# A change to a kernel

A Trainium2 kernel in raw Bass. Each change is traced through the code before it is run; then its result is given, and at the end why.

## The kernel

This version passes the check below. Parts that the changes do not touch are left out, as marked.

~~~python
import concourse.bass as bass
from concourse import mybir
from contextlib import ExitStack
F32 = mybir.dt.float32
F32R = mybir.dt.float32r
F16 = mybir.dt.float16
I32 = mybir.dt.int32
U32 = mybir.dt.uint32
ALU = mybir.AluOpType
ACT = mybir.ActivationFunctionType
AX = mybir.AxisListType
class Tally:
    def __init__(self, sem):
        self.sem, self.n, self.off = sem, 0, 0
    def mark(self, ins):
        ins.then_inc(self.sem, 1)
        self.n += 1
        return self.n + self.off
    def now(self):
        return self.n + self.off
def window_regs(eng, win, NW, at, G):
    first = eng.value_load(win[0:1, bass.ds(at, 1)], min_val=0, max_val=G - 1)
    number = eng.value_load(win[0:1, bass.ds(NW + at, 1)], min_val=1, max_val=G)
    before = eng.value_load(win[0:1, bass.ds(2 * NW + at, 1)], min_val=0, max_val=NW * G)
    return first, number, before
def program(nc, x, src, dst, rel, ln_w, w_rel, w_root, conv_b, wo, rw, rb, w1, b1, w2, b2, sw1, sb1, sw2, sb2, out):
    N, D = x.shape
    E = src.shape[0]
    R, _, F = w_rel.shape
    NE, _, HID = w1.shape
    NS = sw1.shape[0]
    NX = NE + NS
    P = 128
    T = -(-N // P)
    rows = [min(P, N - t * P) for t in range(T)]
    KD = D // P
    KH = HID // P
    NP = 628
    NL = NP // 2
    CE = 125
    CG = 4
    EG = CG * CE
    G = E // EG
    assert G * EG == E
    KEYS = R * N
    WK = 126
    WD = WK // R
    NW = -(-KEYS // WK)
    ND = NW * WD
    NSRC = N + 1
    NSL = NSRC // 2
    FK = 96
    KF = -(-F // FK)
    frows = [min(FK, F - k * FK) for k in range(KF)]
    DH = D // 2
    ctx = ExitStack()
    with ctx:
        def sb(name, shape, dt=F32):
            return ctx.enter_context(nc.sbuf_tensor(name, shape, dt))
        def sem(name):
            return ctx.enter_context(nc.semaphore(name))
        xt = sb("xt", [P, 2, KD, NP], F32R)
        y_acc = sb("y_acc", [P, T, D])
        ident = sb("ident", [P, P])
        W_REL, W_ROOT, W_O = R * KD * F, KD * F, KF * D
        UNIT = KD * HID
        assert UNIT == KH * D
        arena_r = sb("arena_r", [P, 8 * UNIT + 4 * KH * NP], F32R)
        at = 0
        def cut(n):
            nonlocal at
            at += n
            return arena_r[:, at - n:at]
        rel_hl = [cut(W_REL).rearrange("p (r k f) -> p r k f", r=R, k=KD) for _ in range(2)]
        root_hl = [cut(W_ROOT).rearrange("p (k f) -> p k f", k=KD) for _ in range(2)]
# ... lines 76 to 78 left out
        at = 0
# ... lines 80 to 85 left out
        dst_i, rel_i = (big[0:G, 5 * D + i * EG:5 * D + (i + 1) * EG].bitcast(I32) for i in range(2))
        assert 5 * D + 2 * EG <= big.shape[1]
        lnw_row = big[:, 4 * D:5 * D]
        a_t = big[:, 0:T * R * ND].rearrange("p (s r d) -> p s r d", s=T, r=R)
        wb = big[:, 0:NX * NP].rearrange("p (e n) -> p e n", e=NX)
        SLOT = KD * F
        raw = sb("raw", [P, 2 * SLOT])
        slot = [raw[:, i * SLOT:(i + 1) * SLOT] for i in range(2)]
        h_at = {0: SLOT - 2 * R * F, 1: SLOT - R * F, 2: 0, 3: SLOT, 4: R * F}
        assert T == len(h_at) and 4 * R * F <= SLOT and SLOT - 2 * R * F >= D
        h_rel = [raw[:, h_at[t]:h_at[t] + R * F].rearrange("p (r f) -> p r f", r=R) for t in range(T)]
        cnt_sb = [raw[0:WK, 2 * SLOT - (u + 1) * NSRC:2 * SLOT - u * NSRC] for u in range(2)]
        assert R * F + 2 * NSRC <= SLOT
        work = sb("work", [P, 2 * D])
        src_i = work[0:G, 0:EG].bitcast(I32)
        key_f = work[0:G, EG:2 * EG]
        src_f = work[0:G, 2 * EG:3 * EG]
        key_hot = [work[0:CE, c * (WK // 2):(c + 1) * (WK // 2)].bitcast(F16) for c in range(CG)]
        hot_at = CG * WK // 2
        src_hot = [work[0:CE, hot_at + c * NSL:hot_at + (c + 1) * NSL].bitcast(F16) for c in range(CG)]
        assert hot_at + CG * NSL <= 2 * D
        x3 = [work[:, i * D:(i + 1) * D] for i in range(2)]
        g_sb = [work[:, i * NP:(i + 1) * NP] for i in range(2)]
        late = sb("late", [P, D])
        iota = late[:, 0:NW * WK // 2].bitcast(F16)
        b2_sb = late[0:NX, :]
        mid = sb("mid", [P, 3 * F])
        z_sb, m_sb, e_sb = (mid[:, i * F:(i + 1) * F] for i in range(3))
        w_t = mid[0:NX, 0:NP]
        key_t = mid[0:CE, 0:CG * G].rearrange("p (j g) -> p j g", j=CG)
        src_t = mid[0:CE, CG * G:2 * CG * G].rearrange("p (j g) -> p j g", j=CG)
        diag = mid[0:WK, 2 * CG * G:2 * CG * G + WK]
        g_t = mid[0:2 * NE, 0:NP]
        bias_row = sb("bias_row", [P, F])
        rw_sb = sb("rw_sb", [P, KD, NE])
        rw_hl = sb("rw_hl", [P, KD, 2, NE], F32R)
        ident_r = sb("ident_r", [P, P], F32R)
        w_hl = sb("w_hl", [P, 2, T, NX], F32R)
        rb_row = sb("rb_row", [P, NE])
        b1_rows = sb("b1_rows", [NX * KH, P])
        b1_t = sb("b1_t", [P, NX * KH])
        zeros = sb("zeros", [1, NSL + 1], F16)
        st = sb("st", [P, 2, 6])
        mv = sb("mv", [P, T, 2])
        rstd = sb("rstd", [P, T])
        minus_half = sb("minus_half", [P, 1])
        rstd_1 = sb("rstd_1", [P, T])
        nmr = sb("nmr", [P, T])
# ... lines 134 to 137 left out
        first_key = sb("first_key", [NW, 1])
        last_key = sb("last_key", [NW, 1])
        down, up, act_a, act_b = (late[0:NW, D - (i + 1) * G:D - i * G] for i in range(4))
        rng = sb("rng", [NW, 4])
        tri = sb("tri", [NW, NW])
        win = sb("win", [1, 3 * NW], I32)
        cnt = sb("cnt", [WK, 2])
        inv = sb("inv", [WK, 2])
        gate = sb("gate", [P, T, NE])
        top = sb("top", [P, T, 8])
        top_i = sb("top_i", [P, T, 8], U32)
        top_f = sb("top_f", [P, T, 2])
        gd = sb("gd", [P, T])
        ge = sb("ge", [P, T])
# ... lines 152 to 156 left out
        ps = [ctx.enter_context(nc.psum_tensor(f"ps{i}", [P, 2, 512], F32)) for i in range(4)]
        def ps_rows(n):
            return ps[n % 2 if n < T else 1][:, :, :].rearrange("p a (b c) -> p (a b) c", c=P)
# ... lines 160 to 167 left out
        s_hi = sem("s_hi")
        s_lo = sem("s_lo")
        s_v = sem("s_v")
# ... lines 171 to 183 left out
        s_xr = sem("s_xr")
        s_xhi = sem("s_xhi")
        s_xlo = sem("s_xlo")
        s_hot = [sem(f"s_hot{u}") for u in range(2)]
        s_used = [sem(f"s_used{u}") for u in range(2)]
        s_c = sem("s_c")
        s_cs = sem("s_cs")
        s_dg = sem("s_dg")
        s_ct = sem("s_ct")
        s_at = sem("s_at")
        s_h = sem("s_h")
        s_hs = sem("s_hs")
        s_agg = sem("s_agg")
        s_m = sem("s_m")
        s_e = sem("s_e")
        s_y = sem("s_y")
        s_yt = sem("s_yt")
        s_yhi = sem("s_yhi")
        s_ylo = sem("s_ylo")
        s_o = sem("s_o")
        s_x2 = sem("s_xtwo")
# ... lines 205 to 227 left out
        NG = 5
        NPAIR = NX // 2
        NRP = NE // 2
        def unit(pair, u):
            return NG + 4 * pair + u
        def w_slot(u):
            return (NG + u) % 2
        block = ctx.enter_context(nc.Block())
        @block.sync
        def _(sp):
            def load_x(t):
                sp.dma_start(y_acc[0:rows[t], t, :], x[t * P:t * P + rows[t], :]).then_inc(s_x[t], 16)
            def raw_free(n):
                if not isinstance(n, int) or n >= 2:
                    sp.wait_ge(s_lo, n - 1)
            load_x(0)
            load_x(1)
            sp.dma_start(lnw_row, ln_w.rearrange("(a n) -> a n", a=1).to_broadcast([P, D])).then_inc(s_lnw, 16)
            for t in range(2, T):
                load_x(t)
            for n in range(R):
                sp.dma_start(slot[n].rearrange("p (k f) -> p k f", k=KD),
                             w_rel[n].rearrange("(k p) f -> p k f", p=P)).then_inc(s_raw[n], 16)
            sp.dma_start(bias_row[:, :], conv_b.rearrange("(a n) -> a n", a=1).to_broadcast([P, F])).then_inc(s_lnw, 16)
            raw_free(2)
            sp.dma_start(slot[0].rearrange("p (k f) -> p k f", k=KD),
# ... lines 254 to 259 left out
            sp.dma_start(rw_sb[:, :, :], rw.rearrange("(k p) e -> p k e", p=P)).then_inc(s_small, 16)
            sp.dma_start(rb_row[:, :], rb.rearrange("(a n) -> a n", a=1).to_broadcast([P, NE])).then_inc(s_small, 16)
            sp.wait_ge(s_c, NW)
            sp.dma_start(b2_sb[0:NE, :], b2).then_inc(s_b2, 16)
            sp.dma_start(b2_sb[NE:NX, :], sb2).then_inc(s_b2, 16)
            sp.wait_ge(s_agg, T)
            def load_pair(w1s, w2s, pair):
                for u in range(4):
                    raw_free(unit(pair, u))
                    s = w_slot(u)
                    if u < 2:
                        sp.dma_start(slot[s][:, 0:UNIT].rearrange("p (k n) -> p k n", k=KD),
                                     w1s(u)).then_inc(s_raw[s], 16)
                    else:
                        sp.dma_start(slot[s][:, 0:UNIT].rearrange("p (k n) -> p k n", k=KH),
                                     w2s(u - 2)).then_inc(s_raw[s], 16)
# ... lines 276 to 286 left out
        N_CONST = 14
        def kf2(v, n):
            return v.rearrange("p (k n) -> p k n", k=n)
# ... lines 290 to 295 left out
        def _(pool):
# ... lines 297 to 323 left out
            def row_scale(t, n):
                r = rows[t]
                pool.wait_ge(s_mv, n + 1)
                own.mark(pool.tensor_scalar(rstd[0:r, t:t + 1], mv[0:r, t, 1:2], 1.0, 1e-5, ALU.mult, ALU.add))
                pool.wait_ge(s_p, own.n)
                own.mark(pool.tensor_tensor(rstd[0:r, t:t + 1], rstd[0:r, t:t + 1], minus_half[0:r, :], ALU.pow))
                pool.wait_ge(s_p, own.n)
                if n < T:
                    own.mark(pool.tensor_scalar(rstd_1[0:r, t:t + 1], rstd[0:r, t:t + 1], 1.0, 1.0,
                                                ALU.mult, ALU.add))
                pool.tensor_scalar(nmr[0:r, t:t + 1], mv[0:r, t, 0:1], rstd[0:r, t:t + 1], -1.0,
                                   ALU.mult, ALU.mult).then_inc(s_ln, 1)
            def unit_lo(n):
                raw_v, hi_v, lo_v = gnn_units[n]
                pool.wait_ge(s_hi, n + 1)
                pool.tensor_tensor(lo_v, raw_v, hi_v.bitcast(F32), ALU.subtract).then_inc(s_lo, 1)
            row_scale(0, 0)
            for t in range(T):
# ... lines 342 to 344 left out
                pool.wait_ge(s_h0, t + 1)
                own.mark(pool.tensor_scalar(rms[0:r, t:t + 1], sumsq[0:r, t:t + 1], 1.0 / D, 1e-6,
                                            ALU.mult, ALU.add))
                pool.wait_ge(s_p, own.n)
                pool.tensor_tensor(rms[0:r, t:t + 1], rms[0:r, t:t + 1], minus_half[0:r, :],
                                   ALU.pow).then_inc(s_rms, 1)
                if t in (1, 2):
                    unit_lo(t - 1)
            for n in range(2, NG):
                unit_lo(n)
            for t in range(T):
                r = rows[t]
                pool.tensor_scalar(y_acc[0:r, t, :], y_acc[0:r, t, :], rstd_1[0:r, t:t + 1], nmr[0:r, t:t + 1],
                                   ALU.mult, ALU.add).then_inc(s_xh, 1)
            for t in range(T):
                row_scale(t, T + t)
        def unit_views(u):
            raw_v = slot[w_slot(u)][:, 0:UNIT]
            if u < 2:
                return [kf2(raw_v, KD)] + [w[:, u] for w in w1_hl]
            return [kf2(raw_v, KH)] + [w[:, u - 2] for w in w2_hl]
        def h_bank(t):
            return 2 if t == 1 else 3
        def projected(w):
            return (2 + w // R, w % R) if w < R * (T - 2) else (None, None)
        def block_of(b):
            return b // 2, b % 2
        @block.scalar
        def _(act):
            v = Tally(s_a)
            for to, frm in ((dst_i, dst), (rel_i, rel), (src_i, src)):
                act.dma_start(to, frm.rearrange("(p e) -> p e", e=EG)).then_inc(s_edge, 16)
            act.dma_start(b1_rows[0:NE * KH, :], b1.rearrange("e (m p) -> (e m) p", p=P)).then_inc(s_b1, 16)
            act.dma_start(b1_rows[NE * KH:NX * KH, :], sb1.rearrange("e (m p) -> (e m) p", p=P)).then_inc(s_b1, 16)
            def split_rows(t, n):
                act.wait_ge(s_xr, n + 1)
                act.activation(xt[:, 0, :, t * P:t * P + rows[t]],
                               ps_rows(n)[:, :, 0:rows[t]], ACT.Copy).then_inc(s_xhi, 1)
            def unit_hi(n):
                raw_v, hi_v, _ = gnn_units[n]
                act.wait_ge(s_raw[n % 2], 16 * (n // 2 + 1))
                act.activation(hi_v, raw_v, ACT.Copy).then_inc(s_hi, 1)
            def h_out(t):
                act.wait_ge(s_h, t + 1)
                act.wait_ge(s_lo, 3 if t < 2 else NG)
                act.activation(h_rel[t][0:rows[t]], ps[h_bank(t)][0:rows[t], :, 0:F], ACT.Copy).then_inc(s_hs, 1)
            for s in range(T + 1):
                if s < T:
                    t, r = s, rows[s]
                    act.wait_ge(s_ln, t + 1)
                    if t >= 2:
                        act.wait_ge(s_xr, t - 1)
                        act.wait_ge(s_n, t - 1)
                    v.mark(act.activation(h0[t % 2][0:r, :], y_acc[0:r, t, :], ACT.Identity,
                                          bias=nmr[0:r, t:t + 1], scale=rstd[0:r, t:t + 1]))
                    act.wait_ge(s_a, v.n)
                    act.activation(xn[t % 2][0:r, :], h0[t % 2][0:r, :], ACT.Square,
                                   accum_out=sumsq[0:r, t:t + 1]).then_inc(s_h0, 1)
                if s >= 1:
                    split_rows(s - 1, s - 1)
                if s in (1, 2, 4):
                    unit_hi(min(s - 1, 2))
                if s == 2:
                    act.wait_ge(s_bt, 1)
                    act.activation(b1_t[:, :], ps[2][:, 1, 0:NX * KH], ACT.Copy).then_inc(s_b1t, 1)
            h_out(0)
            unit_hi(3)
            h_out(1)
            unit_hi(4)
            act.wait_ge(s_small, 32)
            act.activation(rw_hl[:, :, 0, :], rw_sb[:, :, :], ACT.Copy).then_inc(s_rw, 1)
            act.activation(ident_r[:, :], ident[:, :], ACT.Copy).then_inc(s_b1t, 1)
            act.wait_ge(s_n, T)
            act.wait_ge(s_lo, 4)
            def window_out(w):
                act.wait_ge(s_ct, w + 1)
                act.activation(a_t[:, 0:T - 1, :, w * WD:(w + 1) * WD],
                               ps[2][:, 0, 0:(T - 1) * WK].rearrange("p (s d r) -> p s r d", s=T - 1, r=R),
                               ACT.Copy)
                act.activation(a_t[0:rows[-1], T - 1, :, w * WD:(w + 1) * WD],
                               ps[2][0:rows[-1], 1, 0:WK].rearrange("p (d r) -> p r d", r=R),
                               ACT.Copy).then_inc(s_at, 1)
            for w in range(NW):
                u = w % 2
                act.wait_ge(s_c, w + 1)
                if w >= 2:
                    act.wait_ge(s_ct, w - 1)
                act.activation(cnt_sb[u].rearrange("p (a n) -> p a n", a=2), ps[u][0:WK, :, 0:NSL], ACT.Copy,
                               accum_out=cnt[:, u:u + 1]).then_inc(s_cs, 1)
                if w >= 1:
                    window_out(w - 1)
                t, r = projected(w)
                if t is not None and r == R - 1:
                    h_out(t)
            window_out(NW - 1)
            for s in range(T + 4):
                if s < T:
                    r = rows[s]
                    act.wait_ge(s_m, s + 1)
                    act.activation(e_sb[0:r, :], m_sb[0:r, :], ACT.Exp).then_inc(s_e, 1)
                t = s - 1
# ... lines 446 to 464 left out
            def split_hi(pair, u):
                n = unit(pair, u)
                raw_v, hi_v, _ = unit_views(u)
                act.wait_ge(s_raw[w_slot(u)], 16 * ((n - w_slot(u)) // 2 + 1) if isinstance(pair, int)
                            else 16 * ((NG + u - w_slot(u)) // 2 + 1) + 32 * pair)
                if u < 2:
                    act.wait_ge(f_h, 2 * KH * pair)
                else:
                    act.wait_ge(f_y, 2 * T * pair)
                act.activation(hi_v, raw_v, ACT.Copy).then_inc(s_hi, 1)
            def hidden(pair, q, first_expert):
                hq = 2 * KH * pair + q
                act.wait_ge(f_h, hq + 1)
                act.wait_ge(f_lo, hq - 1) if not isinstance(hq, int) or hq >= 1 else None
                e = first_expert + q // KH
                col = b1_t[:, bass.ds(e * KH + q % KH, 1)] if not isinstance(e, int) else \
                    b1_t[:, e * KH + q % KH:e * KH + q % KH + 1]
                act.activation(g_sb[q % 2].rearrange("p (a n) -> p a n", a=2), ps[q % 2][:, :, 0:NL],
                               ACT.Gelu, bias=col).then_inc(f_g, 1)
            def hidden_hi(pair, q):
                hq = 2 * KH * pair + q
                act.wait_ge(f_m, hq + 1)
                act.wait_ge(f_y, 2 * T * pair)
                act.activation(ht_hl[0][:, q, :], g_sb[q % 2], ACT.Copy).then_inc(f_hi, 1)
            def pair_act(pair, first_expert, last):
                if isinstance(pair, int) and pair == 0:
                    split_hi(0, 0)
                    split_hi(0, 1)
                    act.wait_ge(s_gt, 1)
                    act.activation(g_t.rearrange("p (a n) -> p a n", a=2), ps[2][0:2 * NE, :, 0:NL],
                                   ACT.Copy).then_inc(s_gts, 1)
                split_hi(pair, 2)
                hidden(pair, 0, first_expert)
# ... lines 498 to 511 left out
            def wb_copy(e):
                act.wait_ge(s_wb, e + 1)
                act.activation(wb[:, e, 0:N + 1], ps[2 + e % 2][:, :, :].rearrange("p a n -> p (a n)")[:, 0:N + 1],
                               ACT.Copy).then_inc(s_wbs, 1)
            pair_act(0, NE, False)
            for e in range(NE):
# ... lines 518 to 522 left out
        def _(dve):
            v = Tally(s_v)
            def step(ins):
                v.mark(ins)
                dve.wait_ge(s_v, v.n)
            dve.wait_ge(s_const, N_CONST)
            dve.wait_ge(s_edge, 48)
# ... lines 530 to 533 left out
            dve.tensor_copy(kmm_b[:, :, :], kmm[:, :].rearrange("p (a b) -> p a b", b=1)
                            .to_broadcast([G, 2, NW])).then_inc(s_kf, 1)
            def stats(t, n, ready, value):
                r = rows[t]
                dve.wait_ge(ready, value)
                for h in range(2):
                    v.mark(dve.bn_stats(st[0:r, h, :], y_acc[0:r, t, h * 512:(h + 1) * 512]))
                dve.wait_ge(s_v, v.n)
                dve.bn_aggr(mv[0:r, t, :], st[0:r, :, :]).then_inc(s_mv, 1)
                dve.wait_ge(s_mv, n + 1)
            def split_rows_lo(t, n):
                dve.wait_ge(s_xhi, n + 1)
                cols = slice(t * P, t * P + rows[t])
                dve.tensor_tensor(xt[:, 1, :, cols], ps_rows(n)[:, :, 0:rows[t]],
                                  xt[:, 0, :, cols].bitcast(F32), ALU.subtract).then_inc(s_xlo, 1)
            def ranges():
                dve.wait_ge(s_kt, 1)
# ... lines 551 to 561 left out
                step(dve.tensor_tensor(rng[:, 3:4], rng[:, 1:2], rng[:, 2:3], ALU.subtract))
                dve.tensor_scalar(rng[:, 3:4], rng[:, 3:4], 1.0, None, ALU.max).then_inc(s_rng, 1)
            for s in range(T + 2):
                if s < T:
                    stats(s, s, s_x[s], 16)
                t = s - 1
                if 0 <= t < T:
# ... lines 569 to 572 left out
                    dve.scalar_tensor_tensor(xn[t % 2][0:r, :], h0[t % 2][0:r, :], rms[0:r, t:t + 1],
                                             lnw_row[0:r, :], ALU.mult, ALU.mult).then_inc(s_n, 1)
                t = s - 2
                if 0 <= t < T:
# ... lines 577 to 579 left out
                if s == 2:
                    dve.wait_ge(s_rt, 1)
                    dve.tensor_copy(win[:, :], ps[3][0:1, 1, 0:3 * NW]).then_inc(s_win, 1)
            dve.wait_ge(s_win, 1)
            def window_hots(w):
                first, number, before = window_regs(dve, win, NW, w, G)
                with dve.Fori(0, number) as j:
                    group = nc.s_assert_within(
                        first + j, 0, G - 1, skip_runtime_bounds_check_because=
                        "first + number is the end of the window's range, at most G whatever the keys are")
                    for h in range(2):
                        dve.wait_ge(s_used[h], before + j + 1)
                        for c in (2 * h, 2 * h + 1):
                            dve.tensor_scalar(key_hot[c], iota[0:CE, w * WK:(w + 1) * WK],
                                              key_t[:, c, bass.ds(group, 1)], None, ALU.is_equal)
                            ins = dve.tensor_scalar(src_hot[c], iota[0:CE, 0:NSRC],
                                                    src_t[:, c, bass.ds(group, 1)], None, ALU.is_equal)
                        ins.then_inc(s_hot[h], 1)
            def window_diag(w):
                u = w % 2
                dve.wait_ge(s_cs, w + 1)
                step(dve.tensor_scalar(cnt[:, u:u + 1], cnt[:, u:u + 1], 1.0, None, ALU.max))
                step(dve.reciprocal(inv[:, u:u + 1], cnt[:, u:u + 1]))
                if w >= 1:
                    dve.wait_ge(s_ct, w)
                dve.tensor_scalar(diag, ident[0:WK, 0:WK], inv[:, u:u + 1], None, ALU.mult).then_inc(s_dg, 1)
            for w in range(NW):
                window_hots(w)
                if w >= 1:
                    window_diag(w - 1)
            window_diag(NW - 1)
            dve.wait_ge(s_rw, 1)
            dve.tensor_tensor(rw_hl[:, :, 1, :], rw_sb[:, :, :], rw_hl[:, :, 0, :].bitcast(F32),
                              ALU.subtract).then_inc(s_rw, 1)
            for s in range(T + 5):
                if s < T:
                    r = rows[s]
                    dve.wait_ge(s_agg, s + 1)
                    if s >= 1:
                        dve.wait_ge(s_yt, s)
                    step(dve.tensor_tensor(z_sb[0:r, :], ps[2 + s % 2][0:r, 0, 0:F], bias_row[0:r, :], ALU.add))
                    dve.tensor_scalar(m_sb[0:r, :], z_sb[0:r, :], 0.0, None, ALU.min).then_inc(s_m, 1)
                    step(dve.tensor_scalar(z_sb[0:r, :], z_sb[0:r, :], 0.0, None, ALU.max))
                    dve.wait_ge(s_e, s + 1)
                    dve.scalar_tensor_tensor(z_sb[0:r, :], e_sb[0:r, :], -1.0, z_sb[0:r, :],
                                             ALU.add, ALU.add).then_inc(s_y, 1)
                t = s - 1
                if 0 <= t < T:
                    dve.wait_ge(s_yhi, t + 1)
                    for k in range(KF):
                        f, r = frows[k], rows[t]
                        ins = dve.tensor_tensor(yt_hl[1][0:f, k, 0:r], ps[2 + t % 2][0:f, 1, k * P:k * P + r],
                                                yt_hl[0][0:f, k, 0:r].bitcast(F32), ALU.subtract)
                    ins.then_inc(s_ylo, 1)
                t = s - 2
                if 0 <= t < T:
# ... lines 636 to 638 left out
                    dve.tensor_tensor(y_acc[0:r, t, :], y_acc[0:r, t, :],
                                      ps[0][0:r, :, :].rearrange("p a n -> p (a n)"), ALU.add).then_inc(s_x2, 1)
                    stats(t, T + t, s_x2, t + 1)
                t = s - 4
                if 0 <= t < T:
                    split_rows_lo(t, T + t)
            def split_lo(pair, u):
                raw_v, hi_v, lo_v = unit_views(u)
                dve.wait_ge(s_hi, unit(pair, u) + 1)
                dve.tensor_tensor(lo_v, raw_v, hi_v.bitcast(F32), ALU.subtract).then_inc(s_lo, 1)
            def route():
                dve.wait_ge(s_g, 1)
                for n in range(2):
                    for t in range(T):
                        r, c = rows[t], (2 * t + n) * NE
                        other = rb_row[0:r, :] if n == 0 else gate[0:r, t, :]
                        v.mark(dve.tensor_tensor(gate[0:r, t, :], ps[3][0:r, 0, c:c + NE], other, ALU.add))
                    dve.wait_ge(s_v, v.n)
                for t in range(T):
                    v.mark(dve.max(top[:, t, :], gate[:, t, :]))
                dve.wait_ge(s_v, v.n)
                for t in range(T):
                    v.mark(dve.max_index(top_i[:, t, :], top[:, t, :], gate[:, t, :]))
                dve.wait_ge(s_v, v.n)
                step(dve.tensor_tensor(gd[:, :], top[:, :, 1], top[:, :, 0], ALU.subtract))
                dve.tensor_copy(top_f[:, :, :], top_i[:, :, 0:2]).then_inc(s_gd, 1)
# ... lines 665 to 674 left out
                step(dve.memset(w_sb[:, :, NE:NX], 1.0 / NS))
                dve.tensor_tensor(w_sb[:, :, 0:NE], hot[:, 0], hot[:, 1], ALU.add).then_inc(s_w, 1)
                dve.wait_ge(s_w, 1)
                step(dve.tensor_copy(w_hl[:, 0], w_sb[:, :, :]))
                dve.tensor_tensor(w_hl[:, 1], w_sb[:, :, :], w_hl[:, 0].bitcast(F32), ALU.subtract).then_inc(s_wr, 1)
            def hidden_scale(pair, q, e):
                hq = 2 * KH * pair + q
                dve.wait_ge(f_g, hq + 1)
                if e is None:
                    dve.tensor_scalar(g_sb[q % 2], g_sb[q % 2], 1.0 / NS, None, ALU.mult).then_inc(f_m, 1)
                else:
                    row = wb[:, bass.ds(e + q // KH, 1), :].rearrange("p a n -> p (a n)") \
                        if not isinstance(e, int) else wb[:, e + q // KH, :]
                    dve.tensor_tensor(g_sb[q % 2], g_sb[q % 2], row, ALU.mult).then_inc(f_m, 1)
            def hidden_lo(pair, q):
                hq = 2 * KH * pair + q
                dve.wait_ge(f_hi, hq + 1)
                dve.tensor_tensor(ht_hl[1][:, q, :], g_sb[q % 2], ht_hl[0][:, q, :].bitcast(F32),
                                  ALU.subtract).then_inc(f_lo, 1)
            def add_block(pair, b):
                t, h = block_of(b)
                n = 2 * T * pair + b
                dve.wait_ge(f_y, n + 1)
                dve.wait_ge(f_acc, n - 2 * T + 1) if not isinstance(pair, int) or pair > 0 else None
                dve.tensor_tensor(y_acc[0:rows[t], t, h * DH:(h + 1) * DH], y_acc[0:rows[t], t, h * DH:(h + 1) * DH],
                                  ps[2 + b % 4 // 2][0:rows[t], b % 2, :], ALU.add).then_inc(f_acc, 1)
            def pair_dve(pair, e, last):
                split_lo(pair, 2)
                for q in range(2):
# ... lines 704 to 730 left out
        def _(pe):
            def hilo(out_ap, parts, start=True, stop=True):
                n = 3 * len(parts)
                k = 0
                for (lh, ll), (rh, rl) in parts:
                    for a, b in ((lh, rh), (lh, rl), (ll, rh)):
                        ins = pe.matmul(out_ap, a, b, start=start and k == 0, stop=stop and k == n - 1)
                        k += 1
                return ins
# ... lines 740 to 751 left out
            pe.wait_ge(s_b1, 32)
            pe.transpose(ps[2][:, 1, 0:NX * KH], b1_rows[:, :], ident[0:NX * KH, 0:NX * KH]).then_inc(s_bt, 1)
            def rows_t(source, ready, t, n):
                pe.wait_ge(ready, t + 1)
                if n >= 2:
                    pe.wait_ge(s_xlo, n - 1 if n < T else n)
                for k in range(KD):
                    ins = pe.transpose(ps_rows(n)[:, k, 0:rows[t]], source[t % 2][0:rows[t], k * P:(k + 1) * P],
                                       ident[0:rows[t], 0:rows[t]])
                ins.then_inc(s_xr, 1)
# ... lines 762 to 765 left out
            pe.matmul(ps[3][0:1, 1, NW:2 * NW], rng[:, 3:4], ident[0:NW, 0:NW], start=True, stop=True)
            pe.matmul(ps[3][0:1, 1, 2 * NW:3 * NW], rng[:, 3:4], tri[:, :], start=True, stop=True).then_inc(s_rt, 1)
            def project(t, r):
                cols = slice(t * P, t * P + rows[t])
                return hilo(ps[h_bank(t)][0:rows[t], r, 0:F],
                            [((xt[:, 0, k, cols], xt[:, 1, k, cols]), (rel_hl[0][:, r, k], rel_hl[1][:, r, k]))
                             for k in range(KD)])
            for t in range(2, T):
                rows_t(xn, s_n, t, t)
                if t < 4:
                    pe.wait_ge(s_xlo, t - 1)
                    if t == 2:
                        pe.wait_ge(s_win, 1)
                        pe.wait_ge(s_lo, R)
                    else:
                        pe.wait_ge(s_b1t, 1)
                    for r in range(R):
                        ins = project(t - 2, r)
                    ins.then_inc(s_h, 1)
            pe.wait_ge(s_xlo, T)
            def window_counts(w):
                first, number, before = window_regs(pe, win, NW, w, G)
                u = w % 2
                if w >= 2:
                    pe.wait_ge(s_cs, w - 1)
                for a in range(2):
                    pe.matmul(ps[u][0:WK, a, 0:NSL], zeros[:, 0:WK], zeros[:, 0:NSL],
                              start=True, stop=False)
                with pe.Fori(0, number) as j:
                    for h in range(2):
                        pe.wait_ge(s_hot[h], before + j + 1)
                        for c in (2 * h, 2 * h + 1):
                            for a in range(2):
                                ins = pe.matmul(ps[u][0:WK, a, 0:NSL], key_hot[c],
                                                src_hot[c][:, a * NSL:(a + 1) * NSL], start=False, stop=False)
                        ins.then_inc(s_used[h], 1)
                for a in range(2):
                    ins = pe.matmul(ps[u][0:WK, a, 0:NSL], zeros[:, 0:WK], zeros[:, 0:NSL],
                                    start=False, stop=True)
                ins.then_inc(s_c, 1)
            def window_transpose(w):
                pe.wait_ge(s_dg, w + 1)
                if w >= 1:
                    pe.wait_ge(s_at, w)
                for s in range(T):
                    ins = pe.matmul(ps[2][0:rows[s], s // 4, (s % 4) * WK:(s % 4 + 1) * WK],
                                    cnt_sb[w % 2][:, s * P:s * P + rows[s]], diag, start=True, stop=True)
                ins.then_inc(s_ct, 1)
            for w in range(NW):
                window_counts(w)
                if w == 0:
                    pe.wait_ge(s_hs, 2)
                else:
                    window_transpose(w - 1)
                t, r = projected(w)
                if t is not None:
                    pe.wait_ge(s_hs, t)
                    ins = project(t, r)
                    if r == R - 1:
                        ins.then_inc(s_h, 1)
            window_transpose(NW - 1)
            def aggregate(t):
                if t >= 2:
                    pe.wait_ge(s_m, t - 1)
                cols = slice(t * P, t * P + rows[t])
                o = ps[2 + t % 2][0:rows[t], 0, 0:F]
                hilo(o, [((xt[:, 0, k, cols], xt[:, 1, k, cols]), (root_hl[0][:, k], root_hl[1][:, k]))
                         for k in range(KD)], stop=False)
                for r in range(R):
                    for s in range(T):
                        ins = pe.matmul(o, a_t[0:rows[s], s, r, cols], h_rel[s][0:rows[s], r, :],
                                        start=False, stop=(r == R - 1 and s == T - 1))
                ins.then_inc(s_agg, 1)
            pe.wait_ge(s_lo, NG)
            pe.wait_ge(s_at, NW)
            pe.wait_ge(s_hs, T)
            for s in range(T + 4):
                if s < T:
                    aggregate(s)
                t = s - 1
                if 0 <= t < T:
                    pe.wait_ge(s_y, t + 1)
                    if t >= 2:
                        pe.wait_ge(s_ylo, t - 1)
                    for k in range(KF):
                        ins = pe.transpose(ps[2 + t % 2][0:frows[k], 1, k * P:k * P + rows[t]],
                                           z_sb[0:rows[t], k * FK:k * FK + frows[k]], ident[0:rows[t], 0:rows[t]])
                    ins.then_inc(s_yt, 1)
                t = s - 2
                if 0 <= t < T:
                    pe.wait_ge(s_ylo, t + 1)
                    if t >= 1:
                        pe.wait_ge(s_x2, t)
# ... lines 859 to 876 left out
            def up_expert(pair, e):
                pe.wait_ge(s_lo, unit(pair, e) + 1)
                for m in range(KH):
                    q = KH * e + m
# ... lines 881 to 889 left out
            def down_pair(pair, bias):
                def part(b, experts, start, stop):
                    t, h = block_of(b)
                    cols = slice(t * P, t * P + rows[t])
                    return hilo(ps[2 + b % 4 // 2][0:rows[t], b % 2, :],
                                [((ht_hl[0][:, KH * e + m, cols], ht_hl[1][:, KH * e + m, cols]),
                                  (w2_hl[0][:, e, m, h * DH:(h + 1) * DH], w2_hl[1][:, e, m, h * DH:(h + 1) * DH]))
                                 for e in experts for m in range(KH)], start=start, stop=stop)
                def opened(b):
                    n = 2 * T * pair + b
                    if not isinstance(n, int) or n >= 4:
                        pe.wait_ge(f_acc, n - 1 if b < 2 else n - 3)
                    return True
                pe.wait_ge(s_lo, unit(pair, 2) + 1)
                pe.wait_ge(f_lo, 2 * KH * pair + KH)
                if bias:
# ... lines 906 to 908 left out
                if bias:
# ... lines 910 to 915 left out
                    ins.then_inc(s_wt, 1)
                pe.wait_ge(s_lo, unit(pair, 3) + 1)
                pe.wait_ge(f_lo, 2 * KH * pair + 2 * KH)
                for b in range(2 * T):
# ... lines 920 to 928 left out
            def pair_pe(pair):
                up_expert(pair, 0)
                up_expert(pair, 1)
                down_pair(pair, False)
# ... lines 933 to 958 left out
INS = ["x", "src", "dst", "edge_type_2", "L0_gnn_ln_weight", "L0_gnn_W_rel", "L0_gnn_W_root", "L0_gnn_conv_bias",
       "L0_gnn_wo_weight", "L0_ffn_rW", "L0_ffn_rb", "L0_ffn_W1", "L0_ffn_b1", "L0_ffn_W2", "L0_ffn_b2",
       "L0_ffn_sW1", "L0_ffn_sb1", "L0_ffn_sW2", "L0_ffn_sb2"]
def kernel(**inputs):
# ... lines 963 to 967 left out
    for name in INS:
        a = np.ascontiguousarray(inputs[name])
        arrays[f"in_{name}"] = a
        args.append(nc.dram_tensor(f"in_{name}", a.shape, mybir.dt.from_np(a.dtype), kind="ExternalInput").ap())
    out = nc.dram_tensor("out", inputs["x"].shape, F32, kind="ExternalOutput").ap()
# ... lines 973 to 975 left out
~~~

## The check

Each version is built for the chip and then run in the instruction-level simulator with its race detector on. The run must end, and the outputs must be finite and agree with the reference within bounds. A version can fail by a data race, a semaphore race, a deadlock, NaN or inf, wrong values, a read of memory that it has not written, or a refusal by the build. The simulator fills memory that was never written with NaN and refuses most reads of bytes that still belong to an earlier tile.

## Change 1, to the kernel above

~~~diff
--- before.py
+++ after.py
@@ -47,8 +47,8 @@
     WD = WK // R
     NW = -(-KEYS // WK)
     ND = NW * WD
-    NSRC = N + 1
-    NSL = NSRC // 2
+    assert NW * WK <= 2048
+    NSRC = T * P
     FK = 96
     KF = -(-F // FK)
     frows = [min(FK, F - k * FK) for k in range(KF)]
@@ -91,19 +91,18 @@
         SLOT = KD * F
         raw = sb("raw", [P, 2 * SLOT])
         slot = [raw[:, i * SLOT:(i + 1) * SLOT] for i in range(2)]
-        h_at = {0: SLOT - 2 * R * F, 1: SLOT - R * F, 2: 0, 3: SLOT, 4: R * F}
-        assert T == len(h_at) and 4 * R * F <= SLOT and SLOT - 2 * R * F >= D
-        h_rel = [raw[:, h_at[t]:h_at[t] + R * F].rearrange("p (r f) -> p r f", r=R) for t in range(T)]
-        cnt_sb = [raw[0:WK, 2 * SLOT - (u + 1) * NSRC:2 * SLOT - u * NSRC] for u in range(2)]
-        assert R * F + 2 * NSRC <= SLOT
+        HF = F + 2
+        h_at = {0: SLOT - 2 * R * HF, 1: SLOT - R * HF, 2: 0, 3: SLOT, 4: SLOT + R * HF}
+        assert T == len(h_at) and 3 * R * HF <= SLOT and SLOT - 2 * R * HF >= D
+        h_rel = [raw[:, h_at[t]:h_at[t] + R * HF].rearrange("p (r f) -> p r f", r=R) for t in range(T)]
         work = sb("work", [P, 2 * D])
         src_i = work[0:G, 0:EG].bitcast(I32)
         key_f = work[0:G, EG:2 * EG]
         src_f = work[0:G, 2 * EG:3 * EG]
-        key_hot = [work[0:CE, c * (WK // 2):(c + 1) * (WK // 2)].bitcast(F16) for c in range(CG)]
         hot_at = CG * WK // 2
-        src_hot = [work[0:CE, hot_at + c * NSL:hot_at + (c + 1) * NSL].bitcast(F16) for c in range(CG)]
-        assert hot_at + CG * NSL <= 2 * D
+        key_hot = work[0:CE, 0:hot_at].bitcast(F16).rearrange("p (c k) -> p c k", c=CG)
+        src_hot = [work[0:CE, hot_at + c * NSRC // 2:hot_at + (c + 1) * NSRC // 2].bitcast(F16) for c in range(CG)]
+        assert hot_at + CG * NSRC // 2 <= 2 * D
         x3 = [work[:, i * D:(i + 1) * D] for i in range(2)]
         g_sb = [work[:, i * NP:(i + 1) * NP] for i in range(2)]
         late = sb("late", [P, D])
@@ -112,9 +111,8 @@
         mid = sb("mid", [P, 3 * F])
         z_sb, m_sb, e_sb = (mid[:, i * F:(i + 1) * F] for i in range(3))
         w_t = mid[0:NX, 0:NP]
-        key_t = mid[0:CE, 0:CG * G].rearrange("p (j g) -> p j g", j=CG)
+        key_t = mid[0:CE, 0:CG * G // 2].bitcast(F16).rearrange("p (j g) -> p j g", j=CG)
         src_t = mid[0:CE, CG * G:2 * CG * G].rearrange("p (j g) -> p j g", j=CG)
-        diag = mid[0:WK, 2 * CG * G:2 * CG * G + WK]
         g_t = mid[0:2 * NE, 0:NP]
         bias_row = sb("bias_row", [P, F])
         rw_sb = sb("rw_sb", [P, KD, NE])
@@ -124,7 +122,7 @@
         rb_row = sb("rb_row", [P, NE])
         b1_rows = sb("b1_rows", [NX * KH, P])
         b1_t = sb("b1_t", [P, NX * KH])
-        zeros = sb("zeros", [1, NSL + 1], F16)
+        zeros = sb("zeros", [1, 4 * WK], F16)
         st = sb("st", [P, 2, 6])
         mv = sb("mv", [P, T, 2])
         rstd = sb("rstd", [P, T])
@@ -141,8 +139,8 @@
         rng = sb("rng", [NW, 4])
         tri = sb("tri", [NW, NW])
         win = sb("win", [1, 3 * NW], I32)
-        cnt = sb("cnt", [WK, 2])
-        inv = sb("inv", [WK, 2])
+        cnt = sb("cnt", [P, R])
+        inv = sb("inv", [P, R])
         gate = sb("gate", [P, T, NE])
         top = sb("top", [P, T, 8])
         top_i = sb("top_i", [P, T, 8], U32)
@@ -187,9 +185,7 @@
         s_hot = [sem(f"s_hot{u}") for u in range(2)]
         s_used = [sem(f"s_used{u}") for u in range(2)]
         s_c = sem("s_c")
-        s_cs = sem("s_cs")
-        s_dg = sem("s_dg")
-        s_ct = sem("s_ct")
+        s_ones = sem("s_ones")
         s_at = sem("s_at")
         s_h = sem("s_h")
         s_hs = sem("s_hs")
@@ -353,6 +349,8 @@
             for n in range(2, NG):
                 unit_lo(n)
             for t in range(T):
+                pool.memset(h_rel[t][:, :, F:HF], 1.0).then_inc(s_ones, 1)
+            for t in range(T):
                 r = rows[t]
                 pool.tensor_scalar(y_acc[0:r, t, :], y_acc[0:r, t, :], rstd_1[0:r, t:t + 1], nmr[0:r, t:t + 1],
                                    ALU.mult, ALU.add).then_inc(s_xh, 1)
@@ -364,9 +362,14 @@
                 return [kf2(raw_v, KD)] + [w[:, u] for w in w1_hl]
             return [kf2(raw_v, KH)] + [w[:, u - 2] for w in w2_hl]
         def h_bank(t):
-            return 2 if t == 1 else 3
+            return 3 - t % 2
         def projected(w):
             return (2 + w // R, w % R) if w < R * (T - 2) else (None, None)
+        def agg_views(t):
+            bank = ps[2 + t % 2][0:rows[t]]
+            cut = 512 - (F + 1)
+            return bank[:, 0, 0:F], [[(0, bank[:, 1, 0:F + 1])],
+                                     [(0, bank[:, 1, F + 1:512]), (cut, bank[:, 0, F:2 * F + 1 - cut])]]
         def block_of(b):
             return b // 2, b % 2
         @block.scalar
@@ -387,7 +390,7 @@
             def h_out(t):
                 act.wait_ge(s_h, t + 1)
                 act.wait_ge(s_lo, 3 if t < 2 else NG)
-                act.activation(h_rel[t][0:rows[t]], ps[h_bank(t)][0:rows[t], :, 0:F], ACT.Copy).then_inc(s_hs, 1)
+                act.activation(h_rel[t][0:rows[t], :, 0:F], ps[h_bank(t)][0:rows[t], :, 0:F], ACT.Copy).then_inc(s_hs, 1)
             for s in range(T + 1):
                 if s < T:
                     t, r = s, rows[s]
@@ -415,28 +418,17 @@
             act.activation(rw_hl[:, :, 0, :], rw_sb[:, :, :], ACT.Copy).then_inc(s_rw, 1)
             act.activation(ident_r[:, :], ident[:, :], ACT.Copy).then_inc(s_b1t, 1)
             act.wait_ge(s_n, T)
-            act.wait_ge(s_lo, 4)
-            def window_out(w):
-                act.wait_ge(s_ct, w + 1)
-                act.activation(a_t[:, 0:T - 1, :, w * WD:(w + 1) * WD],
-                               ps[2][:, 0, 0:(T - 1) * WK].rearrange("p (s d r) -> p s r d", s=T - 1, r=R),
-                               ACT.Copy)
-                act.activation(a_t[0:rows[-1], T - 1, :, w * WD:(w + 1) * WD],
-                               ps[2][0:rows[-1], 1, 0:WK].rearrange("p (d r) -> p r d", r=R),
-                               ACT.Copy).then_inc(s_at, 1)
             for w in range(NW):
                 u = w % 2
                 act.wait_ge(s_c, w + 1)
-                if w >= 2:
-                    act.wait_ge(s_ct, w - 1)
-                act.activation(cnt_sb[u].rearrange("p (a n) -> p a n", a=2), ps[u][0:WK, :, 0:NSL], ACT.Copy,
-                               accum_out=cnt[:, u:u + 1]).then_inc(s_cs, 1)
-                if w >= 1:
-                    window_out(w - 1)
+                act.activation(a_t[:, 0:T - 1, :, w * WD:(w + 1) * WD],
+                               ps[u][:, 0, 0:(T - 1) * WK].rearrange("p (s d r) -> p s r d", s=T - 1, r=R),
+                               ACT.Copy)
+                act.activation(a_t[:, T - 1, :, w * WD:(w + 1) * WD],
+                               ps[u][:, 1, 0:WK].rearrange("p (d r) -> p r d", r=R), ACT.Copy).then_inc(s_at, 1)
                 t, r = projected(w)
                 if t is not None and r == R - 1:
                     h_out(t)
-            window_out(NW - 1)
             for s in range(T + 4):
                 if s < T:
                     r = rows[s]
@@ -583,31 +575,23 @@
             dve.wait_ge(s_win, 1)
             def window_hots(w):
                 first, number, before = window_regs(dve, win, NW, w, G)
+                window_keys = iota[0:CE, w * WK:(w + 1) * WK].rearrange("p (a k) -> p a k", a=1) \
+                    .to_broadcast([CE, 2, WK])
                 with dve.Fori(0, number) as j:
                     group = nc.s_assert_within(
                         first + j, 0, G - 1, skip_runtime_bounds_check_because=
                         "first + number is the end of the window's range, at most G whatever the keys are")
                     for h in range(2):
                         dve.wait_ge(s_used[h], before + j + 1)
+                        cs = slice(2 * h, 2 * h + 2)
+                        dve.tensor_tensor(key_hot[:, cs, :], window_keys,
+                                          key_t[:, cs, bass.ds(group, 1)].to_broadcast([CE, 2, WK]), ALU.is_equal)
                         for c in (2 * h, 2 * h + 1):
-                            dve.tensor_scalar(key_hot[c], iota[0:CE, w * WK:(w + 1) * WK],
-                                              key_t[:, c, bass.ds(group, 1)], None, ALU.is_equal)
                             ins = dve.tensor_scalar(src_hot[c], iota[0:CE, 0:NSRC],
                                                     src_t[:, c, bass.ds(group, 1)], None, ALU.is_equal)
                         ins.then_inc(s_hot[h], 1)
-            def window_diag(w):
-                u = w % 2
-                dve.wait_ge(s_cs, w + 1)
-                step(dve.tensor_scalar(cnt[:, u:u + 1], cnt[:, u:u + 1], 1.0, None, ALU.max))
-                step(dve.reciprocal(inv[:, u:u + 1], cnt[:, u:u + 1]))
-                if w >= 1:
-                    dve.wait_ge(s_ct, w)
-                dve.tensor_scalar(diag, ident[0:WK, 0:WK], inv[:, u:u + 1], None, ALU.mult).then_inc(s_dg, 1)
             for w in range(NW):
                 window_hots(w)
-                if w >= 1:
-                    window_diag(w - 1)
-            window_diag(NW - 1)
             dve.wait_ge(s_rw, 1)
             dve.tensor_tensor(rw_hl[:, :, 1, :], rw_sb[:, :, :], rw_hl[:, :, 0, :].bitcast(F32),
                               ALU.subtract).then_inc(s_rw, 1)
@@ -617,7 +601,17 @@
                     dve.wait_ge(s_agg, s + 1)
                     if s >= 1:
                         dve.wait_ge(s_yt, s)
-                    step(dve.tensor_tensor(z_sb[0:r, :], ps[2 + s % 2][0:r, 0, 0:F], bias_row[0:r, :], ALU.add))
+                    root_o, agg_o = agg_views(s)
+                    for k in range(R):
+                        v.mark(dve.tensor_scalar(cnt[0:r, k:k + 1], agg_o[k][-1][1][:, -1:], 1.0, None, ALU.max))
+                    step(dve.tensor_tensor(z_sb[0:r, :], root_o, bias_row[0:r, :], ALU.add))
+                    step(dve.reciprocal(inv[0:r, :], cnt[0:r, :]))
+                    for k in range(R):
+                        for at, o in agg_o[k]:
+                            n = min(at + o.shape[1], F) - at
+                            v.mark(dve.scalar_tensor_tensor(z_sb[0:r, at:at + n], o[:, 0:n], inv[0:r, k:k + 1],
+                                                            z_sb[0:r, at:at + n], ALU.mult, ALU.add))
+                        dve.wait_ge(s_v, v.n)
                     dve.tensor_scalar(m_sb[0:r, :], z_sb[0:r, :], 0.0, None, ALU.min).then_inc(s_m, 1)
                     step(dve.tensor_scalar(z_sb[0:r, :], z_sb[0:r, :], 0.0, None, ALU.max))
                     dve.wait_ge(s_e, s + 1)
@@ -787,58 +781,49 @@
                 first, number, before = window_regs(pe, win, NW, w, G)
                 u = w % 2
                 if w >= 2:
-                    pe.wait_ge(s_cs, w - 1)
-                for a in range(2):
-                    pe.matmul(ps[u][0:WK, a, 0:NSL], zeros[:, 0:WK], zeros[:, 0:NSL],
-                              start=True, stop=False)
+                    pe.wait_ge(s_at, w - 1)
+                full, last = ps[u][:, 0, 0:(T - 1) * WK], ps[u][:, 1, 0:WK]
+                for o in (full, last):
+                    pe.matmul(o, zeros[:, 0:P], zeros[:, 0:o.shape[1]], start=True, stop=False)
                 with pe.Fori(0, number) as j:
                     for h in range(2):
                         pe.wait_ge(s_hot[h], before + j + 1)
                         for c in (2 * h, 2 * h + 1):
-                            for a in range(2):
-                                ins = pe.matmul(ps[u][0:WK, a, 0:NSL], key_hot[c],
-                                                src_hot[c][:, a * NSL:(a + 1) * NSL], start=False, stop=False)
+                            for s in range(T):
+                                o = full[:, s * WK:(s + 1) * WK] if s < T - 1 else last
+                                ins = pe.matmul(o, src_hot[c][:, s * P:(s + 1) * P], key_hot[:, c, :],
+                                                start=False, stop=False)
                         ins.then_inc(s_used[h], 1)
-                for a in range(2):
-                    ins = pe.matmul(ps[u][0:WK, a, 0:NSL], zeros[:, 0:WK], zeros[:, 0:NSL],
-                                    start=False, stop=True)
+                for o in (full, last):
+                    ins = pe.matmul(o, zeros[:, 0:P], zeros[:, 0:o.shape[1]], start=False, stop=True)
                 ins.then_inc(s_c, 1)
-            def window_transpose(w):
-                pe.wait_ge(s_dg, w + 1)
-                if w >= 1:
-                    pe.wait_ge(s_at, w)
-                for s in range(T):
-                    ins = pe.matmul(ps[2][0:rows[s], s // 4, (s % 4) * WK:(s % 4 + 1) * WK],
-                                    cnt_sb[w % 2][:, s * P:s * P + rows[s]], diag, start=True, stop=True)
-                ins.then_inc(s_ct, 1)
             for w in range(NW):
                 window_counts(w)
-                if w == 0:
-                    pe.wait_ge(s_hs, 2)
-                else:
-                    window_transpose(w - 1)
                 t, r = projected(w)
                 if t is not None:
-                    pe.wait_ge(s_hs, t)
+                    if t >= 2:
+                        pe.wait_ge(s_hs, t - 1)
                     ins = project(t, r)
                     if r == R - 1:
                         ins.then_inc(s_h, 1)
-            window_transpose(NW - 1)
             def aggregate(t):
                 if t >= 2:
-                    pe.wait_ge(s_m, t - 1)
+                    pe.wait_ge(s_ylo, t - 1)
                 cols = slice(t * P, t * P + rows[t])
-                o = ps[2 + t % 2][0:rows[t], 0, 0:F]
-                hilo(o, [((xt[:, 0, k, cols], xt[:, 1, k, cols]), (root_hl[0][:, k], root_hl[1][:, k]))
-                         for k in range(KD)], stop=False)
+                root_o, agg_o = agg_views(t)
+                hilo(root_o, [((xt[:, 0, k, cols], xt[:, 1, k, cols]), (root_hl[0][:, k], root_hl[1][:, k]))
+                         for k in range(KD)])
                 for r in range(R):
-                    for s in range(T):
-                        ins = pe.matmul(o, a_t[0:rows[s], s, r, cols], h_rel[s][0:rows[s], r, :],
-                                        start=False, stop=(r == R - 1 and s == T - 1))
+                    for at, o in agg_o[r]:
+                        for s in range(T):
+                            ins = pe.matmul(o, a_t[0:rows[s], s, r, cols],
+                                            h_rel[s][0:rows[s], r, at:at + o.shape[1]],
+                                            start=(s == 0), stop=(s == T - 1))
                 ins.then_inc(s_agg, 1)
             pe.wait_ge(s_lo, NG)
             pe.wait_ge(s_at, NW)
             pe.wait_ge(s_hs, T)
+            pe.wait_ge(s_ones, T)
             for s in range(T + 4):
                 if s < T:
                     aggregate(s)
~~~

### Trace

1. The diff in order.
- `NSRC` becomes `T * P`, `NSL` goes, and `assert NW * WK <= 2048` is new.
- `h_rel` rows widen to `HF = F + 2` and move in `raw`; `cnt_sb` goes.
- `key_hot` becomes one view, `src_hot` widens, `key_t` becomes F16, `diag` goes.
- `zeros` is `[1, 4 * WK]`; `cnt` and `inv` are `[P, R]`.
- `s_cs`, `s_dg` and `s_ct` go; `s_ones` comes.
- GpSimd memsets columns F:HF of each `h_rel`.
- `h_bank` alternates ps[3]/ps[2]; `agg_views` lays out ps[2] or ps[3].
- ScalarE copies window counts straight from ps[0]/ps[1] to `a_t`; `wait_ge(s_lo, 4)` goes.
- VectorE builds two key one-hots at once, drops `window_diag`, and divides by counts after aggregation.
- TensorE counts with sources on partitions; `window_transpose` goes; `aggregate` forms three results and waits on `s_ylo`.

2. Shapes. `h_at` fixes T = 5. The two 512-wide `bn_stats` halves make D = 1024, so KD = 8. The old assertion 4RF <= 8F, with r as a bank index, gives R = 2. `NSRC = N + 1` was halved and N + 1 fits NP = 628; take N = 625 for the counts, so rows[4] = 113, NW = 10 and ND = 630. F is not printed. The new assertion needs 4F - 8 >= 1024, and `agg_views` needs 3F - 510 <= 512, so F must lie in 258..340. FK = 96 suggests 288, which is used below; F = 256 would trip the assertion, but then chunks of 96 would be an odd choice.

3. Are the one-hots in bounds and exact? `hot_at` = 252 words, so `key_hot` is 504 F16 = 4 x 126. `src_hot` ends at 252 + 4*320 = 1532 <= 2048. `iota[0:CE, 0:640]` lies in 1260 columns. Keys stay below 1260, and F16 holds integers to 2048 exactly. The writer of `key_t` is left out; a copy into that view converts the dtype. The new `tensor_tensor` has two SBUF inputs, both starting at partition 0, so the different-quadrant hang in the Trainium skill's VectorE page does not arise. Both broadcasts give [125, 2, 126], matching the output.

4. Window matmuls. `full` is 504 fp32 in bank 0 of ps[u], `last` 126 in bank 1. The zero matmul with `start=True` covers all 504 (or 126) columns of 128 partitions, so the later `start=False` products add onto zero. `src_hot[c][:, s*P:(s+1)*P]` is [125, 128], `key_hot[:, c, :]` is [125, 126], output [128, 126]. `zeros[:, 0:504]` fits exactly; its memset is left out. Sources 625..639 match no edge, so those rows are zero. No group in a bank is restarted before its close.

5. Window ordering. w = 0 and 1 write ps[0] and ps[1] after `pe.wait_ge(s_xlo, T)`, when the old row transposes have been read. w = 2 waits `s_at >= 1`, sent by the second ScalarE copy of window 0; w = 9 waits 8. That queue is strict FIFO, so the first copy has also been issued ahead and finished its bank first. `key_hot` reuse still waits `s_used[h] >= before + j + 1`. The `s_c` count still reaches NW for the `b2_sb` load over `iota`.

6. Did the removed `s_lo >= 4` protect anything else? It guarded `cnt_sb`, which lay in the tail of slot 1. The copies now write `a_t` in `big`, after `s_n >= T` and after ScalarE itself waited for every `s_xr`. The full 128 rows of s = 4 stay inside `a_t`. Nothing else loses its guard.

7. Projection banks. t = 0..4 use ps[3], 2, 3, 2, 3. `project(2)` at w = 0 waits `s_hs >= 1`, so `h_out(0)` has read ps[3]. `project(3)` at w = 2 waits 2, so ps[2] is free. `project(4)` at w = 4 waits 3, sent by `h_out(2)` at ScalarE's w = 1. That needs `s_h >= 3` from TensorE's w = 1 and `s_lo >= 5`, which GpSimd reaches without any window result. No cycle appears. `project(1)` still waits `s_b1t`.

8. Does `h_rel` trample a raw load? With F = 288, HF = 290 and SLOT = 2304: starts are 1144, 1724, 0, 2304, 2884. Ranges of 580 are disjoint. t = 0, 1 are written after `s_lo >= 3`, and the assertion leaves D words at the head of slot 0. The load of that unit is left out, but the assertion names the same bound as before. The others are written after `s_lo >= NG`.

9. The ones. GpSimd has run all five `unit_lo`, each after `s_hi`, so ScalarE's reads and the loads are over. Its own subtract may still be reading slot 1 when the memset of `h_rel[3]` follows; both touch the same partitions through the same Q7 core, and the Trainium skill's GPSIMD page says a core starts the next instruction after finishing its share. This is a write after a read on a core's own partitions, not a read across cores. ScalarE writes 0:F, the memset F:HF: disjoint. `pe.wait_ge(s_ones, T)` orders the reads.

10. Aggregate layout. Root sits in bank 0, 0:288; r = 0 in bank 1, 0:289; r = 1 takes bank 1, 289:512 (223), then bank 0, 288:354 (66). Does `start=True` on a later group destroy root or r = 0? Each group has closed before the next opens in its bank, and the Trainium skill's PSUM page states that the flag clears bits, not data. So finished sums survive.

11. The epilogue. The last column of `agg_o[k][-1]` is the count for both k. `step` on the root add also waits for both `cnt` writes; the reciprocal is stepped too. r = 1 adds n = 223 at 0, then min(289, 288) - 223 = 65 at 223, covering 288. Each instruction has at most one PSUM tensor input, and each k ends with a wait on `s_v`. `at` and `cut` are local names, so the outer ones are untouched.

12. Reuse of ps[2]/ps[3]. The y transposes write bank 1 after `s_y`, behind VectorE's reads. `aggregate(2)` waits `s_ylo >= 1`: VectorE gives it in its s = 1 trip, needing `s_agg >= 2` and `s_yt >= 1`, both sent in TensorE's s = 1 trip. `aggregate(4)` waits 3, from VectorE's s = 3 trip, needing `s_yt >= 3` from TensorE's s = 3. No deadlock follows. `s_ylo` comes after `s_yhi`, so ScalarE's read is over too. The gate transposes in `ps[3]` are left out; their old columns already overlapped root.

13. Space grows by 380 bytes in `zeros`; the total cannot be formed from printed lines.

14. No fault was found. The riskiest new access is the r = 1 result sharing both banks with others; sequential groups and `pe.wait_ge(s_ylo, t - 1)` close it. Residual doubt lies in F, the unseen `key_t` writer and the GpSimd memset behind `unit_lo`. The forecast is a pass.

Verdict before the run: it passes the check (chance of passing: 80 in 100).

### Result

The version failed with a data race.

~~~text
RaceCondition: Single-core race (core 0)
WRITE(raw) without proper synchronization with prior op READ(raw) which is Pool instruction #54, but this WRITE is only synchronized with Pool instructions through #52.
Prior Instruction I-217 :  PL TensorTensor wait:S[s_hi]>=5 out=[dt.float32r@arena_r_set+18848:[[21408, 94], [1, 1024]]] in=[dt.float32@raw_set:[[4576, 94], [1, 1024]], dt.float32@arena_r_set+15776:[[21408, 94], [1, 1024]]] op=AluOpType.subtract  update:S[s_lo]++1
Current Instruction I-220 :  PL Memset out=[dt.float32@raw_set+286:[[4576, 128], [288, 2], [1, 2]]] mode=Const constant=1065353216  update:S[s_ones]++1
~~~

## Trying a fix

Step 9 saw this overlap and dismissed it. The prior line is `unit_lo(4)`: Pool #54, `s_hi` >= 5, reading `raw` words 0:1024 on 94 partitions. The current line is the new `pool.memset`. The row pitch 4576 gives SLOT = 2288, F = 286 and HF = 288, so start 286 with step 288 is `h_rel[2]`, at `h_at` 0. Nothing between them waits for the subtract's completion; program order does not count here. Coverage through #52 fits `unit_lo(2)`, likely reached through `raw_free(4)`, which waits `s_lo` >= 3. The memsets of `h_rel[3]` and `h_rel[4]`, at 2288 and 2864, have the same slip against `unit_lo(3)` in slot 1. A repair must supply completion of `unit_lo(4)` before the memset of `h_rel[2]`, and of `unit_lo(3)` before those of `h_rel[3]` and `h_rel[4]`; one wait ahead of the loop covers all three overlapping places.

~~~diff
--- before.py
+++ after.py
@@ -349,4 +349,5 @@
             for n in range(2, NG):
                 unit_lo(n)
+            pool.wait_ge(s_lo, NG)
             for t in range(T):
                 pool.memset(h_rel[t][:, :, F:HF], 1.0).then_inc(s_ones, 1)
~~~

All five increments of `s_lo` come from subtracts issued earlier on GpSimd, so the wait orders both slots' reads before the memsets and cannot deadlock. VectorE's later increments follow the five counted ones. No count or space changes. The risk is a fault this one hid: the aggregate groups sharing banks, or left-out users of `ps[3]` and `key_t`. With F = 286 the r = 1 pieces are 225 and 62 columns and still fit. Chance of passing: 85 in 100.

The patched version passed the check.

The run confirms that the patch removes the reported race and shows no second fault; the patched version was not run on a chip. It cures the fault by real order, and keeps the change. It gives up overlap for `h_rel[0]` and `h_rel[1]`, whose memsets meet neither pending read. "Step 9 saw this overlap" is false: it named `h_rel[3]`, slot 1. The `h_rel[3]` and `h_rel[4]` claims guess at left-out `gnn_units`, and no run tested them alone.

## Why change 1 failed

The rule that decides the case comes from the message: issue order on Pool does not order a compute instruction's write after an earlier compute instruction's read for the race detector. Before the change only ScalarE wrote `h_rel`, behind `act.wait_ge(s_lo, 3 if t < 2 else NG)`.

Only the checker objects here: both operands start at partition 0, so each Q7 core touches its own 16 partitions, and the Trainium skill's GPSIMD page has a core start the next instruction after finishing its share. A chip was not run.

The trace in hindsight. Step 9 went wrong. It raised the suspicion of a memset behind GpSimd's own subtract, and closed it with "a write after a read on a core's own partitions". That argues about the chip; the check includes a race detector, and no wait on Pool between `unit_lo(4)` and the memset of `h_rel[2]` covered that subtract. It also named only `h_rel[3]` and slot 1, while the reported pair lies in slot 0; a report for `h_rel[3]` is likely but was not seen. `row_scale`, with `pool.wait_ge(s_p, own.n)` between dependent Pool instructions, showed that program order is not relied on there.

Step 8's "The others are written after `s_lo >= NG`" holds for ScalarE's columns, and for the memset's only in the patched version.

Steps 2, 8, 10 and 11 used F = 288. With 286 the starts are 1136, 1712, 0, 2288 and 2864; r = 1 splits into 225 and 62 columns, and its adds cover 225 and 61. The layout conclusions stand.

To carry over. When a new Pool write lands in a buffer that an earlier Pool instruction reads, look between the read and the write for an explicit drain on Pool, or for a wait on Pool that can pass only after the read is complete. It may be on the read's own semaphore or reach it through other engines. Judge the race detector separately from the chip, since same-core order on the chip does not satisfy the detector.
